# A change to a kernel

A Trainium2 kernel in Tile. Each change is traced through the code before it is run; then its result is given, and at the end why.

## The reference

~~~python
import numpy as np
import jax
import jax.numpy as jnp
def _softmax(x, axis=-1):
    return jax.nn.softmax(x, axis=axis)
def _gelu(x):
    return jax.nn.gelu(x, approximate=True)
def _silu(x):
    return jax.nn.silu(x)
def _sigmoid(x):
    return jax.nn.sigmoid(x)
def _layernorm(x, axis=-1, eps=1e-05):
    m = jnp.mean(x, axis=axis, keepdims=True)
    v = jnp.var(x, axis=axis, keepdims=True)
    return (x - m) / jnp.sqrt(v + eps)
def _scatter_add(tgt, idx, src, axis=0):
    return tgt.at[idx].add(src)
def _segment_sum(src, seg, n):
    return jax.ops.segment_sum(src, seg, n)
kernel_name = 'mk_adaln_ffn_d1_seqx_r2_eb3615'
def setup_inputs(seed: int=0):
    np.random.seed(seed)
    _w = jnp.asarray
    def _rec_inputs():
        import jax
        import jax.numpy as jnp
        _rk = jax.random.key(seed)
        x = -0.0003929 + 0.9999 * jax.random.normal(jax.random.fold_in(_rk, 1), (4, 1024, 512), jnp.float32)
        _lenS = 1024 - jax.random.randint(jax.random.fold_in(_rk, 7), (4,), 0, max(1, 1024 // 4) + 1, jnp.int32)
        _lenS2 = 1024 - jax.random.randint(jax.random.fold_in(_rk, 8), (4,), 0, max(1, 1024 // 4) + 1, jnp.int32)
        itok_B_0_63 = jax.random.randint(jax.random.fold_in(_rk, 11), (4,), 0, 64, jnp.int32)
        return (x, itok_B_0_63)
    x, itok_B_0_63 = _rec_inputs()
    def _L0_cond_setup():
        import jax, jax.numpy as jnp
        import numpy as np
        NUM_CATEGORIES = 64
        INPUT_DIM = 512
        HIDDEN_DIM = 512
        B = 128
        S = 64
        key = jax.random.key(seed)
        kx, kc, kw = jax.random.split(key, 3)
        x = jax.random.normal(kx, (B, S, INPUT_DIM), dtype=jnp.float32)
        cat_ids = jax.random.randint(kc, (B,), 0, NUM_CATEGORIES, dtype=jnp.int32)
        W = 0.02 * jax.random.normal(kw, (NUM_CATEGORIES, INPUT_DIM, HIDDEN_DIM), dtype=jnp.float32)
        b = jnp.zeros((NUM_CATEGORIES, HIDDEN_DIM), dtype=jnp.float32)
        return {'x': x, 'cat_ids': cat_ids, 'W': W, 'b': b}
    _L0_cond_all = _L0_cond_setup()
    _L0_cond_in = {k: v for k, v in _L0_cond_all.items() if k in ('W', 'b')}
    del _L0_cond_all
    def _L0_ffn_setup():
        import math
        import jax, jax.numpy as jnp
        import numpy as np
        B, S, D, F, E = (8, 1024, 512, 2048, 8)
        CAPACITY_FACTOR = 1.0
        key = jax.random.key(seed)
        k1, k2, k3, k4 = jax.random.split(key, 4)
        x = jax.random.normal(k1, (B, S, D), dtype=jnp.float32)
        Wr = jax.random.normal(k2, (D, E), dtype=jnp.float32) * (1.0 / math.sqrt(D))
        W1 = jax.random.normal(k3, (E, D, F), dtype=jnp.float32) * (1.0 / math.sqrt(D))
        W2 = jax.random.normal(k4, (E, F, D), dtype=jnp.float32) * (1.0 / math.sqrt(F))
        return {'x': x, 'Wr': Wr, 'W1': W1, 'W2': W2}
    _L0_ffn_all = _L0_ffn_setup()
    _L0_ffn_in = {k: v for k, v in _L0_ffn_all.items() if k in ('Wr', 'W1', 'W2')}
    del _L0_ffn_all
    return {'x': x, 'itok_B_0_63': itok_B_0_63, 'L0_cond_W': _L0_cond_in['W'], 'L0_cond_b': _L0_cond_in['b'], 'L0_ffn_Wr': _L0_ffn_in['Wr'], 'L0_ffn_W1': _L0_ffn_in['W1'], 'L0_ffn_W2': _L0_ffn_in['W2']}
def reference(x, itok_B_0_63, L0_cond_W, L0_cond_b, L0_ffn_Wr, L0_ffn_W1, L0_ffn_W2):
    import jax
    import jax.numpy as jnp
    def _L0_cond_ref(x, cat_ids, W, b):
        import jax, jax.numpy as jnp
        import numpy as np
        NUM_CATEGORIES = 64
        INPUT_DIM = 512
        HIDDEN_DIM = 512
        B = 128
        S = 64
        selected_W = W[cat_ids]
        selected_b = b[cat_ids]
        out = jnp.einsum('bsd,bdh->bsh', x, selected_W) + selected_b[:, None, :]
        return out
    def _L0_ffn_ref(x, Wr, W1, W2):
        import math
        import jax, jax.numpy as jnp
        import numpy as np
        B, S, D, F, E = (8, 1024, 512, 2048, 8)
        CAPACITY_FACTOR = 1.0
        b, s, d = x.shape
        t = b * s
        cap = max(math.ceil(t * CAPACITY_FACTOR / E), 1)
        xf = x.reshape(t, d)
        probs = jax.nn.softmax(xf.astype(jnp.float32) @ Wr, axis=-1)
        eidx = jnp.argmax(probs, axis=-1)
        p_tok = jnp.take_along_axis(probs, eidx[:, None], axis=1)[:, 0]
        onehot = jax.nn.one_hot(eidx, E, dtype=jnp.int32)
        rank_all = jnp.cumsum(onehot, axis=0) - onehot
        rank = jnp.take_along_axis(rank_all, eidx[:, None], axis=1)[:, 0]
        keep = rank < cap
        slot = jnp.where(keep, rank, cap)
        dispatch = jnp.zeros((E, cap + 1), dtype=jnp.int32).at[eidx, slot].set(jnp.arange(t, dtype=jnp.int32))
        valid = jnp.zeros((E, cap + 1), dtype=bool).at[eidx, slot].set(keep)
        dispatch = dispatch[:, :cap]
        valid = valid[:, :cap]
        xe = xf[dispatch]
        h = jnp.maximum(jnp.einsum('ecd,edf->ecf', xe, W1), 0.0)
        ye = jnp.einsum('ecf,efd->ecd', h, W2)
        pe = p_tok[dispatch]
        ye = ye * (pe * valid.astype(ye.dtype))[:, :, None]
        y = jnp.zeros((t, d), dtype=x.dtype).at[dispatch.reshape(-1)].add(ye.reshape(E * cap, d).astype(x.dtype))
        return y.reshape(b, s, d)
    x = x + _L0_ffn_ref(_L0_cond_ref(x, itok_B_0_63, L0_cond_W, L0_cond_b), L0_ffn_Wr, L0_ffn_W1, L0_ffn_W2)
    return x
_drawn_inputs = setup_inputs
def setup_inputs(seed=0):
    import zlib
    import numpy as np
    out = dict(_drawn_inputs(seed))
    spreads = {'L0_cond_b': (0.0, 0.1)}
    factors = {}
    for name, (base, spread) in spreads.items():
        noise = np.random.default_rng([zlib.crc32(name.encode()), seed]).standard_normal(out[name].shape)
        drawn = base * np.exp(spread * noise) if base else spread * noise
        out[name] = jnp.asarray(drawn.astype(out[name].dtype))
    for name, factor in factors.items():
        out[name] = (out[name] * factor).astype(out[name].dtype)
    return out
~~~

## The kernel

This version passes the check below.

~~~python
from contextlib import ExitStack
import concourse.bass as bass
import concourse.tile as tile
from concourse import mybir
from concourse.masks import make_identity, make_upper_triangular
from concourse._compat import with_exitstack
F32 = mybir.dt.float32
I32 = mybir.dt.int32
AF = mybir.ActivationFunctionType
ALU = mybir.AluOpType
AX = mybir.AxisListType
PSUM = bass.MemoryType.PSUM
DRAM = bass.MemoryType.DRAM
P = 128
FAR = 8192.0
@with_exitstack
def kernel_body(
    ctx: ExitStack,
    tc: tile.TileContext,
    x: bass.AP,
    cat: bass.AP,
    cond_w: bass.AP,
    cond_b: bass.AP,
    wr: bass.AP,
    w1: bass.AP,
    w2: bass.AP,
    out: bass.AP,
):
    nc = tc.nc
    B, S, D = x.shape
    NCAT = cond_w.shape[0]
    E, _, F = w1.shape
    T = B * S
    CAP = -(-T // E)
    KC = D // P
    NT = T // P
    GT = S // P
    XT = 4
    SC = CAP // P
    FB = 4
    NFB = F // (FB * P)
    NS = E * SC
    xf = x.rearrange("b s d -> (b s) d")
    of = out.rearrange("b s d -> (b s) d")
    const = ctx.enter_context(tc.tile_pool(name="const", bufs=1))
    dram = ctx.enter_context(tc.tile_pool(name="dram", bufs=1, space=DRAM))
    w1p = ctx.enter_context(tc.tile_pool(name="w1p", bufs=6))
    w2p = ctx.enter_context(tc.tile_pool(name="w2p", bufs=5))
    cat_sb = const.tile([1, B], I32, name="cat_sb")
    nc.sync.dma_start(out=cat_sb, in_=cat.unsqueeze(0))
    wr_sb = const.tile([P, KC, E], F32, name="wr_sb")
    nc.scalar.dma_start(out=wr_sb, in_=wr.rearrange("(kc p) e -> p kc e", p=P))
    ident = const.tile([P, P], F32, name="ident")
    make_identity(nc, ident)
    before = const.tile([P, P], F32, name="before")
    make_upper_triangular(nc, before, diag=False)
    ones = const.tile([P, P], F32, name="ones")
    nc.gpsimd.memset(ones, 1.0)
    def counted(name, shape, pattern, base=0, per_partition=0):
        whole = const.tile(shape, I32, name=f"{name}_i")
        nc.gpsimd.iota(whole, pattern=pattern, base=base, channel_multiplier=per_partition)
        real = const.tile(shape, F32, name=name)
        nc.vector.tensor_copy(real, whole)
        return real
    lane = counted("lane", [P, P], [[1, P]])
    tok = counted("tok", [P, NT], [[P, NT]], per_partition=1)
    first = counted("first", [P, E], [[-1, E]], base=E)
    steps = counted("steps", [P, SC + 1], [[P, SC + 1]])
    tok_far = const.tile([P, NT], F32, name="tok_far")
    nc.vector.tensor_scalar(tok_far, tok, FAR, None, ALU.add)
    carry = const.tile([P, E], F32, name="carry")
    nc.vector.memset(carry, 0.0)
    xc_dram = dram.tile([T, D], F32, name="xc_dram")
    table = const.tile([P, 3, NS], F32, name="table")
    src_row = const.tile([P, NS], I32, name="src_row")
    dst_row = const.tile([P, NS], I32, name="dst_row")
    weights = {}
    def load_weights(e, fb):
        a = w1p.tile([P, KC, FB * P], F32, tag="w1", name=f"w1_{e}_{fb}")
        nc.sync.dma_start(
            out=a,
            in_=w1[e, :, fb * FB * P : (fb + 1) * FB * P].rearrange("(kc p) f -> p kc f", p=P),
        )
        b = w2p.tile([P, FB, D], F32, tag="w2", name=f"w2_{e}_{fb}")
        nc.sync.dma_start(
            out=b,
            in_=w2[e, fb * FB * P : (fb + 1) * FB * P, :].rearrange("(fc p) d -> p fc d", p=P),
        )
        weights[e, fb] = (a, b)
    with (
        tc.tile_pool(name="cw", bufs=2) as cwp,
        tc.tile_pool(name="xin", bufs=5) as xin,
        tc.tile_pool(name="xco", bufs=2) as xco,
        tc.tile_pool(name="xt", bufs=3) as xtp,
        tc.tile_pool(name="rt", bufs=2) as rt,
        tc.tile_pool(name="lo", bufs=4) as lop,
        tc.tile_pool(name="ps_t", bufs=2, space=PSUM) as ps_t,
        tc.tile_pool(name="ps_x", bufs=2, space=PSUM) as ps_x,
        tc.tile_pool(name="ps_l", bufs=2, space=PSUM) as ps_l,
        tc.tile_pool(name="ps_r", bufs=1, space=PSUM) as ps_r,
        tc.tile_pool(name="ps_s", bufs=1, space=PSUM) as ps_s,
    ):
        slots = ps_s.tile([P, 3 * NS], F32, name="slots")
        cond, xrows, xT, xc, xcT, logits = {}, {}, {}, {}, {}, {}
        def load_batch(b):
            n = nc.sync.value_load(cat_sb[0:1, b : b + 1], min_val=0, max_val=NCAT - 1)
            w = cwp.tile([P, KC, D], F32, tag="cw", name=f"cw_{b}")
            nc.sync.dma_start(
                out=w,
                in_=cond_w[bass.ds(n, 1), :, :].rearrange("o (kc p) h -> p (o kc) h", p=P),
            )
            bias = cwp.tile([P, D], F32, tag="cb", name=f"cb_{b}")
            nc.sync.dma_start(
                out=bias, in_=cond_b[bass.ds(n, 1), :].to_broadcast([P, D])
            )
            cond[b] = (w, bias)
        def load_x(c):
            t = xin.tile([P, XT, D], F32, tag="x", name=f"x_{c}")
            nc.sync.dma_start(
                out=t,
                in_=xf[c * XT * P : (c + 1) * XT * P, :].rearrange("(j p) d -> p j d", p=P),
            )
            xrows[c] = t
        def transposed(i, src, tag):
            ps = ps_t.tile([P, KC, P], F32, tag="t", name=f"ps_{tag}_{i}")
            for kc in range(KC):
                nc.tensor.transpose(ps[:, kc, :], src[:, kc * P : (kc + 1) * P], ident)
            t = xtp.tile([P, KC, P], F32, tag=tag, name=f"{tag}_{i}")
            nc.scalar.copy(t, ps)
            return t
        def transpose_x(i):
            xT[i] = transposed(i, xrows[i // XT][:, i % XT, :], "xT")
        def linear(i):
            w, bias = cond[i // GT]
            ps = ps_x.tile([P, D], F32, tag="xc", name=f"ps_xc_{i}")
            t = xT.pop(i)
            for kc in range(KC):
                nc.tensor.matmul(
                    ps, lhsT=t[:, kc, :], rhs=w[:, kc, :], start=(kc == 0), stop=(kc == KC - 1)
                )
            c = i // XT
            if i % XT == 0:
                xc[c] = xco.tile([P, XT, D], F32, tag="xc", name=f"xc_{c}")
            nc.vector.tensor_tensor(xc[c][:, i % XT, :], ps, bias, ALU.add)
            if i % XT == XT - 1:
                nc.scalar.dma_start(
                    out=xc_dram[c * XT * P : (c + 1) * XT * P, :].rearrange(
                        "(j p) d -> p j d", p=P
                    ),
                    in_=xc[c],
                )
        def transpose_xc(i):
            xcT[i] = transposed(i, xc[i // XT][:, i % XT, :], "xcT")
        def router(i):
            g, j = divmod(i, GT)
            if j == 0:
                logits[g] = ps_l.tile([P, GT, E], F32, tag="lg", name=f"lg_{g}")
            t = xcT.pop(i)
            for kc in range(KC):
                nc.tensor.matmul(
                    logits[g][:, j, :],
                    lhsT=t[:, kc, :],
                    rhs=wr_sb[:, kc, :],
                    start=(kc == 0),
                    stop=(kc == KC - 1),
                )
        def over_experts(ap):
            return ap.unsqueeze(2).to_broadcast([P, GT, E])
        routed = {}
        def choose(g):
            lg = logits.pop(g)
            top = rt.tile([P, GT], F32, tag="top", name=f"top_{g}")
            nc.vector.tensor_reduce(top, lg, AX.X, ALU.max)
            won = rt.tile([P, GT, E], F32, tag="won", name=f"won_{g}")
            nc.vector.tensor_tensor(won, lg, over_experts(top), ALU.is_equal)
            nc.vector.tensor_tensor(
                won, won, first.unsqueeze(1).to_broadcast([P, GT, E]), ALU.mult
            )
            best = rt.tile([P, GT], F32, tag="best", name=f"best_{g}")
            nc.vector.tensor_reduce(best, won, AX.X, ALU.max)
            hot = rt.tile([P, GT, E], F32, tag="hot", name=f"hot_{g}")
            nc.vector.tensor_tensor(hot, won, over_experts(best), ALU.is_equal)
            ex = rt.tile([P, GT, E], F32, tag="ex", name=f"ex_{g}")
            nc.vector.tensor_tensor(ex, lg, over_experts(top), ALU.subtract)
            nc.scalar.activation(ex, ex, AF.Exp)
            total = rt.tile([P, GT], F32, tag="total", name=f"total_{g}")
            nc.vector.tensor_reduce(total, ex, AX.X, ALU.add)
            prob = rt.tile([P, GT], F32, tag="prob", name=f"prob_{g}")
            nc.vector.reciprocal(prob, total)
            past = rt.tile([P, GT, E], F32, tag="past", name=f"past_{g}")
            nc.vector.tensor_copy(past[:, 0, :], carry)
            for j in range(1, GT):
                nc.vector.tensor_tensor(
                    past[:, j, :], past[:, j - 1, :], hot[:, j - 1, :], ALU.add
                )
            nc.vector.tensor_tensor(carry, past[:, GT - 1, :], hot[:, GT - 1, :], ALU.add)
            routed[g] = (hot, prob, past)
        def rank(g):
            hot, prob, past = routed[g]
            rk = ps_r.tile([P, GT, E], F32, tag="rk", name=f"rk_{g}")
            nc.tensor.matmul(rk, lhsT=before, rhs=hot, start=True, stop=False)
            nc.tensor.matmul(rk, lhsT=ones, rhs=past, start=False, stop=True)
            own = rt.tile([P, GT, E], F32, tag="own", name=f"own_{g}")
            nc.vector.tensor_tensor(own, rk, hot, ALU.mult)
            r = rt.tile([P, GT], F32, tag="r", name=f"r_{g}")
            nc.vector.tensor_reduce(r, own, AX.X, ALU.add)
            ge = rt.tile([P, GT, SC + 1], F32, tag="ge", name=f"ge_{g}")
            nc.vector.tensor_tensor(
                ge,
                r.unsqueeze(2).to_broadcast([P, GT, SC + 1]),
                steps.unsqueeze(1).to_broadcast([P, GT, SC + 1]),
                ALU.is_ge,
            )
            blk = rt.tile([P, GT], F32, tag="blk", name=f"blk_{g}")
            nc.vector.tensor_reduce(blk, ge[:, :, 1:SC], AX.X, ALU.add)
            lo = rt.tile([P, GT], F32, tag="lo", name=f"lo_{g}")
            nc.vector.scalar_tensor_tensor(lo, blk, -float(P), r, ALU.mult, ALU.add)
            at = rt.tile([P, GT, SC], F32, tag="at", name=f"at_{g}")
            nc.vector.tensor_tensor(at, ge[:, :, 0:SC], ge[:, :, 1 : SC + 1], ALU.subtract)
            put = rt.tile([P, GT, 3, NS], F32, tag="put", name=f"put_{g}")
            for e in range(E):
                nc.vector.tensor_tensor(
                    put[:, :, 0, e * SC : (e + 1) * SC],
                    at,
                    hot[:, :, e : e + 1].to_broadcast([P, GT, SC]),
                    ALU.mult,
                )
            for k, value in ((1, tok[:, g * GT : (g + 1) * GT]), (2, prob)):
                nc.vector.tensor_tensor(
                    put[:, :, k, :],
                    put[:, :, 0, :],
                    value.unsqueeze(2).to_broadcast([P, GT, NS]),
                    ALU.mult,
                )
            left = rt.tile([P, GT], I32, tag="left", name=f"left_{g}")
            short = rt.tile([P, GT], F32, tag="short", name=f"short_{g}")
            nc.vector.tensor_copy(short, ge[:, :, SC])
            nc.vector.scalar_tensor_tensor(
                left, short, -FAR, tok_far[:, g * GT : (g + 1) * GT], ALU.mult, ALU.add
            )
            for j in range(GT):
                i = g * GT + j
                nc.gpsimd.indirect_dma_start(
                    out=of,
                    out_offset=bass.IndirectOffsetOnAxis(ap=left[:, j : j + 1], axis=0),
                    in_=xrows[i // XT][:, i % XT, :],
                    in_offset=None,
                    bounds_check=T - 1,
                    oob_is_err=False,
                )
            routed[g] = (lo, put)
        def fill(g):
            lo, put = routed.pop(g)
            for j in range(GT):
                i = g * GT + j
                at = lop.tile([P, P], F32, tag="lane_of", name=f"lane_of_{i}")
                nc.vector.tensor_scalar(at, lane, lo[:, j : j + 1], None, ALU.is_equal)
                nc.tensor.matmul(
                    slots,
                    lhsT=at,
                    rhs=put[:, j, :, :].rearrange("p k n -> p (k n)"),
                    start=(i == 0),
                    stop=(i == NT - 1),
                )
        load_batch(0)
        load_x(0)
        load_x(1)
        later = []
        for i in range(NT + 8):
            if i < NT and i % XT == 0:
                c = i // XT + 2
                if c < NT // XT:
                    if (c * XT) % GT == 0:
                        load_batch(c * XT // GT)
                    load_x(c)
                if 2 <= i // XT < 2 + NFB:
                    load_weights(0, i // XT - 2)
            if i < NT:
                transpose_x(i)
            if 0 <= i - 1 < NT:
                linear(i - 1)
            if 0 <= i - 2 < NT:
                transpose_xc(i - 2)
            if 0 <= i - 3 < NT:
                router(i - 3)
                if (i - 3) % GT == GT - 1:
                    g = (i - 3) // GT
                    choose(g)
                    later += [(i + 2, rank, g), (i + 4, fill, g)]
            for due, f, g in later:
                if due == i:
                    f(g)
        nc.vector.tensor_copy(table.rearrange("p k n -> p (k n)"), slots)
        nc.vector.tensor_copy(src_row, table[:, 1, :])
        far = rt.tile([P, NS], F32, tag="far", name="far")
        nc.vector.tensor_scalar(far, table[:, 1, :], FAR, None, ALU.add)
        nc.vector.scalar_tensor_tensor(dst_row, table[:, 0, :], -FAR, far, ALU.mult, ALU.add)
    xg = ctx.enter_context(tc.tile_pool(name="xg", bufs=SC))
    xr = ctx.enter_context(tc.tile_pool(name="xr", bufs=2 * SC))
    xep = ctx.enter_context(tc.tile_pool(name="xep", bufs=2))
    hp = ctx.enter_context(tc.tile_pool(name="hp", bufs=2))
    yp = ctx.enter_context(tc.tile_pool(name="yp", bufs=4))
    ps_e = ctx.enter_context(tc.tile_pool(name="ps_e", bufs=1, space=PSUM))
    ps_h = ctx.enter_context(tc.tile_pool(name="ps_h", bufs=3, space=PSUM))
    ps_y = ctx.enter_context(tc.tile_pool(name="ps_y", bufs=1, space=PSUM))
    rows, residual, xeT = {}, {}, {}
    def gather(e):
        for c in range(SC):
            n = e * SC + c
            for pool, source, into in ((xg, xc_dram, rows), (xr, xf, residual)):
                t = pool.tile([P, D], F32, tag="rows", name=f"rows_{n}")
                nc.gpsimd.indirect_dma_start(
                    out=t,
                    out_offset=None,
                    in_=source,
                    in_offset=bass.IndirectOffsetOnAxis(ap=src_row[:, n : n + 1], axis=0),
                )
                into[n] = t
    def transpose_rows(e):
        t = xep.tile([P, KC, CAP], F32, tag="xeT", name=f"xeT_{e}")
        for c in range(SC):
            r = rows.pop(e * SC + c)
            ps = ps_e.tile([P, KC, P], F32, tag="t", name=f"ps_e_{e}_{c}")
            for kc in range(KC):
                nc.tensor.transpose(ps[:, kc, :], r[:, kc * P : (kc + 1) * P], ident)
            nc.vector.tensor_copy(t[:, :, c * P : (c + 1) * P], ps)
        xeT[e] = t
    gather(0)
    transpose_rows(0)
    for e in range(E):
        if e + 1 < E:
            gather(e + 1)
        ys = [ps_y.tile([P, D], F32, tag=f"y{c}", name=f"y_{e}_{c}") for c in range(SC)]
        for fb in range(NFB):
            if e + 1 < E:
                load_weights(e + 1, fb)
            a, b = weights.pop((e, fb))
            h = hp.tile([P, FB, CAP], F32, tag="h", name=f"h_{e}_{fb}")
            for fc in range(FB):
                ps = ps_h.tile([P, CAP], F32, tag="h", name=f"ps_h_{e}_{fb}_{fc}")
                for kc in range(KC):
                    nc.tensor.matmul(
                        ps,
                        lhsT=a[:, kc, fc * P : (fc + 1) * P],
                        rhs=xeT[e][:, kc, :],
                        start=(kc == 0),
                        stop=(kc == KC - 1),
                    )
                nc.scalar.activation(h[:, fc, :], ps, AF.Relu)
            if fb == NFB - 1 and e + 1 < E:
                transpose_rows(e + 1)
            for fc in range(FB):
                for c in range(SC):
                    nc.tensor.matmul(
                        ys[c],
                        lhsT=h[:, fc, c * P : (c + 1) * P],
                        rhs=b[:, fc, :],
                        start=(fb == 0 and fc == 0),
                        stop=(fb == NFB - 1 and fc == FB - 1),
                    )
        for c in range(SC):
            n = e * SC + c
            y = yp.tile([P, D], F32, tag="y", name=f"yo_{e}_{c}")
            nc.vector.scalar_tensor_tensor(
                y, ys[c], table[:, 2, n : n + 1], residual.pop(n), ALU.mult, ALU.add
            )
            nc.gpsimd.indirect_dma_start(
                out=of,
                out_offset=bass.IndirectOffsetOnAxis(ap=dst_row[:, n : n + 1], axis=0),
                in_=y,
                in_offset=None,
                bounds_check=T - 1,
                oob_is_err=False,
            )
_INS = ["x", "itok_B_0_63", "L0_cond_W", "L0_cond_b", "L0_ffn_Wr", "L0_ffn_W1", "L0_ffn_W2"]
_OUTS = [((4, 1024, 512), "float32")]
def kernel(**inputs):
    import numpy as _np
    import concourse.bacc as _bacc
    import concourse.tile as _tile
    from concourse import mybir as _mybir
    from concourse.bass_utils import run_bass_kernel_spmd as _run
    nc = _bacc.Bacc("TRN2", target_bir_lowering=False, num_devices=1)
    arrays, args = {}, []
    for name in _INS:
        a = _np.ascontiguousarray(inputs[name])
        arrays[f"in_{name}_dram"] = a
        args.append(
            nc.dram_tensor(
                f"in_{name}_dram", a.shape, _mybir.dt.from_np(a.dtype), kind="ExternalInput"
            ).ap()
        )
    for i, (shape, dtype) in enumerate(_OUTS):
        dt = _mybir.dt.from_np(_np.dtype(dtype))
        args.append(nc.dram_tensor(f"out_{i}_dram", shape, dt, kind="ExternalOutput").ap())
    with _tile.TileContext(nc) as tc:
        kernel_body(tc, *args)
    r = _run(nc, [arrays], core_ids=[0])
    return r.results[0]["out_0_dram"]
~~~

## The check

Each version is built for the chip and then run in the instruction-level simulator with its race detector on. The run must end, and the outputs must be finite and agree with the reference within bounds. A version can fail by a data race, a semaphore race, a deadlock, NaN or inf, wrong values, a read of memory that it has not written, or a refusal by the build. The simulator fills memory that was never written with NaN and refuses most reads of bytes that still belong to an earlier tile. Tile gives a tile its slot at its first write; tiles of one tag take their slots in the order in which the code first writes them, while other ready work may be reordered; a deadlock over slots is found when the kernel is built. The race detector takes semaphore waits and drains, with what follows from them, as order. Queue order serves between TensorE's matmuls and transposes, except in the row-tile case below; on another engine it does not order a compute instruction's write after an earlier compute instruction's read, whatever the distance. It also counts as data races, when nothing orders them, two engines on one PSUM bank and 32-partition quadrant, reads included; two matmuls from different row tiles of one tiling mode into one bank and quadrant; and two Pool instructions in which different Q7 cores both read or both write the same 16 partitions, the cores being counted from each operand's start partition. A wait on an engine's compute instruction covers its earlier compute instructions. Most reads of SBUF or PSUM bytes last written under another tensor's name are refused, padding included.

## Change 1, to the kernel above

~~~diff
--- before.py
+++ after.py
@@ -5,6 +5,7 @@
 from concourse.masks import make_identity, make_upper_triangular
 from concourse._compat import with_exitstack
 F32 = mybir.dt.float32
+BF16 = mybir.dt.bfloat16
 I32 = mybir.dt.int32
 AF = mybir.ActivationFunctionType
 ALU = mybir.AluOpType
@@ -36,22 +37,30 @@
     NT = T // P
     GT = S // P
     XT = 4
+    CT = XT * P
+    CB = GT // XT
     SC = CAP // P
     FB = 4
     NFB = F // (FB * P)
     NS = E * SC
+    Q = 32
+    PC, TC, XC = D, D + 1, D + 2
+    ROW = XC + D
     xf = x.rearrange("b s d -> (b s) d")
     of = out.rearrange("b s d -> (b s) d")
     const = ctx.enter_context(tc.tile_pool(name="const", bufs=1))
     dram = ctx.enter_context(tc.tile_pool(name="dram", bufs=1, space=DRAM))
-    w1p = ctx.enter_context(tc.tile_pool(name="w1p", bufs=6))
-    w2p = ctx.enter_context(tc.tile_pool(name="w2p", bufs=5))
+    w1p = ctx.enter_context(tc.tile_pool(name="w1p", bufs=3))
+    w2p = ctx.enter_context(tc.tile_pool(name="w2p", bufs=4))
+    def unordered(group, ins):
+        tc.declare_no_dep(ins.ins, group=group, reason="distinct rows")
+        tc.add_to_no_dep_group(group, ins.ins)
     cat_sb = const.tile([1, B], I32, name="cat_sb")
     nc.sync.dma_start(out=cat_sb, in_=cat.unsqueeze(0))
-    wr_sb = const.tile([P, KC, E], F32, name="wr_sb")
-    nc.scalar.dma_start(out=wr_sb, in_=wr.rearrange("(kc p) e -> p kc e", p=P))
     ident = const.tile([P, P], F32, name="ident")
     make_identity(nc, ident)
+    zeros = const.tile([P, XC], F32, name="zeros")
+    nc.gpsimd.memset(zeros, 0.0)
     before = const.tile([P, P], F32, name="before")
     make_upper_triangular(nc, before, diag=False)
     ones = const.tile([P, P], F32, name="ones")
@@ -62,18 +71,11 @@
         real = const.tile(shape, F32, name=name)
         nc.vector.tensor_copy(real, whole)
         return real
-    lane = counted("lane", [P, P], [[1, P]])
-    tok = counted("tok", [P, NT], [[P, NT]], per_partition=1)
+    near = counted("near", [P, NT], [[P, NT]], base=-int(FAR), per_partition=1)
     first = counted("first", [P, E], [[-1, E]], base=E)
-    steps = counted("steps", [P, SC + 1], [[P, SC + 1]])
-    tok_far = const.tile([P, NT], F32, name="tok_far")
-    nc.vector.tensor_scalar(tok_far, tok, FAR, None, ALU.add)
     carry = const.tile([P, E], F32, name="carry")
     nc.vector.memset(carry, 0.0)
-    xc_dram = dram.tile([T, D], F32, name="xc_dram")
-    table = const.tile([P, 3, NS], F32, name="table")
-    src_row = const.tile([P, NS], I32, name="src_row")
-    dst_row = const.tile([P, NS], I32, name="dst_row")
+    slots = dram.tile([T, ROW], F32, name="slots")
     weights = {}
     def load_weights(e, fb):
         a = w1p.tile([P, KC, FB * P], F32, tag="w1", name=f"w1_{e}_{fb}")
@@ -89,19 +91,17 @@
         weights[e, fb] = (a, b)
     with (
         tc.tile_pool(name="cw", bufs=2) as cwp,
-        tc.tile_pool(name="xin", bufs=5) as xin,
-        tc.tile_pool(name="xco", bufs=2) as xco,
+        tc.tile_pool(name="rows", bufs=4) as rowp,
         tc.tile_pool(name="xt", bufs=3) as xtp,
+        tc.tile_pool(name="wrp", bufs=1) as wrp,
+        tc.tile_pool(name="junk", bufs=1) as junkp,
         tc.tile_pool(name="rt", bufs=2) as rt,
-        tc.tile_pool(name="lo", bufs=4) as lop,
         tc.tile_pool(name="ps_t", bufs=2, space=PSUM) as ps_t,
-        tc.tile_pool(name="ps_x", bufs=2, space=PSUM) as ps_x,
-        tc.tile_pool(name="ps_l", bufs=2, space=PSUM) as ps_l,
+        tc.tile_pool(name="ps_x", bufs=3, space=PSUM) as ps_x,
+        tc.tile_pool(name="ps_l", bufs=1, space=PSUM) as ps_l,
         tc.tile_pool(name="ps_r", bufs=1, space=PSUM) as ps_r,
-        tc.tile_pool(name="ps_s", bufs=1, space=PSUM) as ps_s,
     ):
-        slots = ps_s.tile([P, 3 * NS], F32, name="slots")
-        cond, xrows, xT, xc, xcT, logits = {}, {}, {}, {}, {}, {}
+        cond, rows, xT, wrc, routed = {}, {}, {}, {}, {}
         def load_batch(b):
             n = nc.sync.value_load(cat_sb[0:1, b : b + 1], min_val=0, max_val=NCAT - 1)
             w = cwp.tile([P, KC, D], F32, tag="cw", name=f"cw_{b}")
@@ -115,221 +115,273 @@
             )
             cond[b] = (w, bias)
         def load_x(c):
-            t = xin.tile([P, XT, D], F32, tag="x", name=f"x_{c}")
+            t = rowp.tile([P, XT, ROW], F32, tag="rows", name=f"rows_{c}")
             nc.sync.dma_start(
-                out=t,
-                in_=xf[c * XT * P : (c + 1) * XT * P, :].rearrange("(j p) d -> p j d", p=P),
-            )
-            xrows[c] = t
-        def transposed(i, src, tag):
-            ps = ps_t.tile([P, KC, P], F32, tag="t", name=f"ps_{tag}_{i}")
-            for kc in range(KC):
-                nc.tensor.transpose(ps[:, kc, :], src[:, kc * P : (kc + 1) * P], ident)
-            t = xtp.tile([P, KC, P], F32, tag=tag, name=f"{tag}_{i}")
-            nc.scalar.copy(t, ps)
-            return t
-        def transpose_x(i):
-            xT[i] = transposed(i, xrows[i // XT][:, i % XT, :], "xT")
-        def linear(i):
-            w, bias = cond[i // GT]
-            ps = ps_x.tile([P, D], F32, tag="xc", name=f"ps_xc_{i}")
-            t = xT.pop(i)
+                out=t[:, :, XC:ROW],
+                in_=xf[c * CT : (c + 1) * CT, :].rearrange("(j p) d -> p j d", p=P),
+            )
+            rows[c] = t
+        def keep_x(c):
+            nc.scalar.dma_start(
+                out=of[c * CT : (c + 1) * CT, :].rearrange("(j p) d -> p j d", p=P),
+                in_=rows[c][:, :, XC:ROW],
+            )
+        def clear(k, n):
+            r = T // n
+            nc.scalar.dma_start(
+                out=slots[k * r : (k + 1) * r, 0:XC].rearrange("(j p) d -> p j d", p=P),
+                in_=zeros.unsqueeze(1).to_broadcast([P, r // P, XC]),
+            )
+        wr_t = wrp.tile([P, E, D], F32, name="wr_t")
+        for k in range(2):
+            half = D // 2
+            raw = w2p.tile([P, FB, D], F32, tag="w2", name=f"wr_raw_{k}")
+            raw = raw.rearrange("p a d -> p (a d)")
+            nc.scalar.dma_start(
+                out=raw,
+                in_=wr[k * half : (k + 1) * half, :]
+                .rearrange("d e -> (d e)")
+                .unsqueeze(0)
+                .to_broadcast([P, half * E]),
+            )
+            put = (nc.scalar.copy, nc.gpsimd.tensor_copy)[k]
+            put(wr_t[:, :, k * half : (k + 1) * half], raw.rearrange("p (d e) -> p e d", e=E))
+        def through(b, part, parts):
+            if b not in wrc:
+                wrc[b] = wrp.tile([P, KC, Q], F32, name=f"wrc_{b}")
+                nc.vector.memset(wrc[b], 0.0)
+            w, _ = cond[b]
+            for e in range(part * E // parts, (part + 1) * E // parts):
+                if b == B - 1:
+                    prod = junkp.tile([P, KC, D], F32, tag="prod", name=f"prod_{b}_{e}")
+                    nc.gpsimd.tensor_tensor(
+                        prod, w, wr_t[:, e : e + 1, :].to_broadcast([P, KC, D]), ALU.mult
+                    )
+                for kc in range(KC):
+                    at = wrc[b][:, kc, e : e + 1]
+                    if b == B - 1:
+                        nc.scalar.activation(
+                            prod[:, kc, :], prod[:, kc, :], AF.Copy, accum_out=at
+                        )
+                    else:
+                        junk = junkp.tile([P, D], BF16, tag="junk", name=f"junk_{b}_{e}_{kc}")
+                        nc.vector.tensor_tensor_reduce(
+                            out=junk,
+                            in0=w[:, kc, :],
+                            in1=wr_t[:, e, :],
+                            op0=ALU.mult,
+                            op1=ALU.add,
+                            scale=1.0,
+                            scalar=0.0,
+                            accum_out=at,
+                        )
+        def transpose_x(c):
+            t = xtp.tile([P, KC, CT], F32, tag="xT", name=f"xT_{c}")
+            for j in range(XT):
+                ps = ps_t.tile([P, KC, P], F32, tag="t", name=f"ps_xT_{c}_{j}")
+                for kc in range(KC):
+                    nc.tensor.transpose(
+                        ps[:, kc, :], rows[c][:, j, XC + kc * P : XC + (kc + 1) * P], ident
+                    )
+                nc.scalar.copy(t[:, :, j * P : (j + 1) * P], ps)
+            xT[c] = t
+        def linear(c, j):
+            w, bias = cond[c // CB]
+            ps = ps_x.tile([P, D], F32, tag="xc", name=f"ps_xc_{c}_{j}")
             for kc in range(KC):
                 nc.tensor.matmul(
-                    ps, lhsT=t[:, kc, :], rhs=w[:, kc, :], start=(kc == 0), stop=(kc == KC - 1)
-                )
-            c = i // XT
-            if i % XT == 0:
-                xc[c] = xco.tile([P, XT, D], F32, tag="xc", name=f"xc_{c}")
-            nc.vector.tensor_tensor(xc[c][:, i % XT, :], ps, bias, ALU.add)
-            if i % XT == XT - 1:
-                nc.scalar.dma_start(
-                    out=xc_dram[c * XT * P : (c + 1) * XT * P, :].rearrange(
-                        "(j p) d -> p j d", p=P
-                    ),
-                    in_=xc[c],
-                )
-        def transpose_xc(i):
-            xcT[i] = transposed(i, xc[i // XT][:, i % XT, :], "xcT")
-        def router(i):
-            g, j = divmod(i, GT)
-            if j == 0:
-                logits[g] = ps_l.tile([P, GT, E], F32, tag="lg", name=f"lg_{g}")
-            t = xcT.pop(i)
-            for kc in range(KC):
-                nc.tensor.matmul(
-                    logits[g][:, j, :],
-                    lhsT=t[:, kc, :],
-                    rhs=wr_sb[:, kc, :],
+                    ps,
+                    lhsT=xT[c][:, kc, j * P : (j + 1) * P],
+                    rhs=w[:, kc, :],
                     start=(kc == 0),
                     stop=(kc == KC - 1),
                 )
+            nc.vector.tensor_tensor(rows[c][:, j, 0:D], ps, bias, ALU.add)
+        def router(b):
+            lg = rt.tile([P, GT, E], F32, tag="lg", name=f"lg_{b}")
+            for k in range(CB):
+                c = b * CB + k
+                ps = ps_l.tile([P, CT], F32, tag="lT", name=f"ps_lT_{c}")
+                for kc in range(KC):
+                    nc.tensor.matmul(
+                        ps[kc * Q : (kc + 1) * Q, :],
+                        lhsT=wrc[b][:, kc, :],
+                        rhs=xT[c][:, kc, :],
+                        start=True,
+                        stop=True,
+                    )
+                part = rt.tile([P, CT], F32, tag="part", name=f"part_{c}")
+                nc.scalar.copy(part, ps)
+                ps = ps_l.tile([P, XT, P], F32, tag="l", name=f"ps_l_{c}")
+                for j in range(XT):
+                    nc.tensor.transpose(ps[:, j, :], part[:, j * P : (j + 1) * P], ident)
+                nc.vector.tensor_reduce(
+                    lg[:, k * XT : (k + 1) * XT, :],
+                    ps.rearrange("p j (g q) -> p j q g", q=Q)[:, :, 0:E, :],
+                    AX.X,
+                    ALU.add,
+                )
+            return lg
         def over_experts(ap):
             return ap.unsqueeze(2).to_broadcast([P, GT, E])
-        routed = {}
-        def choose(g):
-            lg = logits.pop(g)
-            top = rt.tile([P, GT], F32, tag="top", name=f"top_{g}")
+        def bias_logits(b):
+            off = rt.tile([P, E], F32, tag="off", name=f"off_{b}")
+            _, bias = cond[b]
+            for k in range(0, E, KC):
+                prod = junkp.tile([P, KC, D], F32, tag="prod", name=f"prodb_{b}_{k}")
+                nc.gpsimd.tensor_tensor(
+                    prod, wr_t[:, k : k + KC, :], bias.unsqueeze(1).to_broadcast([P, KC, D]), ALU.mult
+                )
+                for e in range(k, k + KC):
+                    nc.scalar.activation(
+                        prod[:, e - k, :], prod[:, e - k, :], AF.Copy, accum_out=off[:, e : e + 1]
+                    )
+            return off
+        def choose(b, lg, off):
+            nc.vector.tensor_tensor(
+                lg, lg, off.unsqueeze(1).to_broadcast([P, GT, E]), ALU.add
+            )
+            top = rt.tile([P, GT], F32, tag="top", name=f"top_{b}")
             nc.vector.tensor_reduce(top, lg, AX.X, ALU.max)
-            won = rt.tile([P, GT, E], F32, tag="won", name=f"won_{g}")
+            won = rt.tile([P, GT, E], F32, tag="won", name=f"won_{b}")
             nc.vector.tensor_tensor(won, lg, over_experts(top), ALU.is_equal)
             nc.vector.tensor_tensor(
                 won, won, first.unsqueeze(1).to_broadcast([P, GT, E]), ALU.mult
             )
-            best = rt.tile([P, GT], F32, tag="best", name=f"best_{g}")
+            best = rt.tile([P, GT], F32, tag="best", name=f"best_{b}")
             nc.vector.tensor_reduce(best, won, AX.X, ALU.max)
-            hot = rt.tile([P, GT, E], F32, tag="hot", name=f"hot_{g}")
+            hot = rt.tile([P, GT, E], F32, tag="hot", name=f"hot_{b}")
             nc.vector.tensor_tensor(hot, won, over_experts(best), ALU.is_equal)
-            ex = rt.tile([P, GT, E], F32, tag="ex", name=f"ex_{g}")
-            nc.vector.tensor_tensor(ex, lg, over_experts(top), ALU.subtract)
-            nc.scalar.activation(ex, ex, AF.Exp)
-            total = rt.tile([P, GT], F32, tag="total", name=f"total_{g}")
-            nc.vector.tensor_reduce(total, ex, AX.X, ALU.add)
-            prob = rt.tile([P, GT], F32, tag="prob", name=f"prob_{g}")
-            nc.vector.reciprocal(prob, total)
-            past = rt.tile([P, GT, E], F32, tag="past", name=f"past_{g}")
+            past = rt.tile([P, GT, E], F32, tag="past", name=f"past_{b}")
             nc.vector.tensor_copy(past[:, 0, :], carry)
             for j in range(1, GT):
                 nc.vector.tensor_tensor(
                     past[:, j, :], past[:, j - 1, :], hot[:, j - 1, :], ALU.add
                 )
             nc.vector.tensor_tensor(carry, past[:, GT - 1, :], hot[:, GT - 1, :], ALU.add)
-            routed[g] = (hot, prob, past)
-        def rank(g):
-            hot, prob, past = routed[g]
-            rk = ps_r.tile([P, GT, E], F32, tag="rk", name=f"rk_{g}")
+            ex = rt.tile([P, GT, E], F32, tag="ex", name=f"ex_{b}")
+            nc.vector.tensor_tensor(ex, lg, over_experts(top), ALU.subtract)
+            nc.scalar.activation(ex, ex, AF.Exp)
+            total = rt.tile([P, GT], F32, tag="total", name=f"total_{b}")
+            nc.vector.tensor_reduce(total, ex, AX.X, ALU.add)
+            prob = rt.tile([P, GT], F32, tag="prob", name=f"prob_{b}")
+            nc.vector.reciprocal(prob, total)
+            routed[b] = (hot, past, best, prob)
+        def rank(b):
+            hot, past, best, prob = routed.pop(b)
+            rk = ps_r.tile([P, GT, E], F32, tag="rk", name=f"rk_{b}")
             nc.tensor.matmul(rk, lhsT=before, rhs=hot, start=True, stop=False)
             nc.tensor.matmul(rk, lhsT=ones, rhs=past, start=False, stop=True)
-            own = rt.tile([P, GT, E], F32, tag="own", name=f"own_{g}")
+            own = rt.tile([P, GT, E], F32, tag="own", name=f"own_{b}")
             nc.vector.tensor_tensor(own, rk, hot, ALU.mult)
-            r = rt.tile([P, GT], F32, tag="r", name=f"r_{g}")
+            r = rt.tile([P, GT], F32, tag="r", name=f"r_{b}")
             nc.vector.tensor_reduce(r, own, AX.X, ALU.add)
-            ge = rt.tile([P, GT, SC + 1], F32, tag="ge", name=f"ge_{g}")
-            nc.vector.tensor_tensor(
-                ge,
-                r.unsqueeze(2).to_broadcast([P, GT, SC + 1]),
-                steps.unsqueeze(1).to_broadcast([P, GT, SC + 1]),
-                ALU.is_ge,
-            )
-            blk = rt.tile([P, GT], F32, tag="blk", name=f"blk_{g}")
-            nc.vector.tensor_reduce(blk, ge[:, :, 1:SC], AX.X, ALU.add)
-            lo = rt.tile([P, GT], F32, tag="lo", name=f"lo_{g}")
-            nc.vector.scalar_tensor_tensor(lo, blk, -float(P), r, ALU.mult, ALU.add)
-            at = rt.tile([P, GT, SC], F32, tag="at", name=f"at_{g}")
-            nc.vector.tensor_tensor(at, ge[:, :, 0:SC], ge[:, :, 1 : SC + 1], ALU.subtract)
-            put = rt.tile([P, GT, 3, NS], F32, tag="put", name=f"put_{g}")
-            for e in range(E):
-                nc.vector.tensor_tensor(
-                    put[:, :, 0, e * SC : (e + 1) * SC],
-                    at,
-                    hot[:, :, e : e + 1].to_broadcast([P, GT, SC]),
-                    ALU.mult,
+            over = rt.tile([P, GT], F32, tag="over", name=f"over_{b}")
+            nc.vector.tensor_scalar(over, r, float(CAP), FAR, ALU.is_ge, ALU.mult)
+            at = rt.tile([P, GT], F32, tag="at", name=f"at_{b}")
+            nc.vector.scalar_tensor_tensor(at, best, -float(CAP), r, ALU.mult, ALU.add)
+            dest = rt.tile([P, GT], I32, tag="dest", name=f"dest_{b}")
+            nc.vector.scalar_tensor_tensor(dest, at, float(E * CAP), over, ALU.add, ALU.add)
+            for k in range(CB):
+                c = b * CB + k
+                span = slice(k * XT, (k + 1) * XT)
+                nc.gpsimd.tensor_copy(rows[c][:, :, PC : PC + 1], prob[:, span].unsqueeze(2))
+                nc.gpsimd.tensor_copy(
+                    rows[c][:, :, TC : TC + 1], near[:, c * XT : (c + 1) * XT].unsqueeze(2)
                 )
-            for k, value in ((1, tok[:, g * GT : (g + 1) * GT]), (2, prob)):
-                nc.vector.tensor_tensor(
-                    put[:, :, k, :],
-                    put[:, :, 0, :],
-                    value.unsqueeze(2).to_broadcast([P, GT, NS]),
-                    ALU.mult,
-                )
-            left = rt.tile([P, GT], I32, tag="left", name=f"left_{g}")
-            short = rt.tile([P, GT], F32, tag="short", name=f"short_{g}")
-            nc.vector.tensor_copy(short, ge[:, :, SC])
-            nc.vector.scalar_tensor_tensor(
-                left, short, -FAR, tok_far[:, g * GT : (g + 1) * GT], ALU.mult, ALU.add
-            )
-            for j in range(GT):
-                i = g * GT + j
+            routed[b] = dest
+        def scatter(c, j):
+            dest = routed[c // CB]
+            k = (c % CB) * XT + j
+            unordered(
+                "slots",
                 nc.gpsimd.indirect_dma_start(
-                    out=of,
-                    out_offset=bass.IndirectOffsetOnAxis(ap=left[:, j : j + 1], axis=0),
-                    in_=xrows[i // XT][:, i % XT, :],
+                    out=slots,
+                    out_offset=bass.IndirectOffsetOnAxis(ap=dest[:, k : k + 1], axis=0),
+                    in_=rows[c][:, j, :],
                     in_offset=None,
                     bounds_check=T - 1,
                     oob_is_err=False,
-                )
-            routed[g] = (lo, put)
-        def fill(g):
-            lo, put = routed.pop(g)
-            for j in range(GT):
-                i = g * GT + j
-                at = lop.tile([P, P], F32, tag="lane_of", name=f"lane_of_{i}")
-                nc.vector.tensor_scalar(at, lane, lo[:, j : j + 1], None, ALU.is_equal)
-                nc.tensor.matmul(
-                    slots,
-                    lhsT=at,
-                    rhs=put[:, j, :, :].rearrange("p k n -> p (k n)"),
-                    start=(i == 0),
-                    stop=(i == NT - 1),
-                )
-        load_batch(0)
-        load_x(0)
-        load_x(1)
-        later = []
-        for i in range(NT + 8):
-            if i < NT and i % XT == 0:
-                c = i // XT + 2
-                if c < NT // XT:
-                    if (c * XT) % GT == 0:
-                        load_batch(c * XT // GT)
-                    load_x(c)
-                if 2 <= i // XT < 2 + NFB:
-                    load_weights(0, i // XT - 2)
-            if i < NT:
-                transpose_x(i)
-            if 0 <= i - 1 < NT:
-                linear(i - 1)
-            if 0 <= i - 2 < NT:
-                transpose_xc(i - 2)
-            if 0 <= i - 3 < NT:
-                router(i - 3)
-                if (i - 3) % GT == GT - 1:
-                    g = (i - 3) // GT
-                    choose(g)
-                    later += [(i + 2, rank, g), (i + 4, fill, g)]
-            for due, f, g in later:
-                if due == i:
-                    f(g)
-        nc.vector.tensor_copy(table.rearrange("p k n -> p (k n)"), slots)
-        nc.vector.tensor_copy(src_row, table[:, 1, :])
-        far = rt.tile([P, NS], F32, tag="far", name="far")
-        nc.vector.tensor_scalar(far, table[:, 1, :], FAR, None, ALU.add)
-        nc.vector.scalar_tensor_tensor(dst_row, table[:, 0, :], -FAR, far, ALU.mult, ALU.add)
-    xg = ctx.enter_context(tc.tile_pool(name="xg", bufs=SC))
-    xr = ctx.enter_context(tc.tile_pool(name="xr", bufs=2 * SC))
+                ),
+            )
+        def fetch(b):
+            load_batch(b)
+            for k in range(CB):
+                load_x(b * CB + k)
+        def route(b):
+            off = bias_logits(b)
+            lg = router(b)
+            choose(b, lg, off)
+        fetch(0)
+        fetch(1)
+        for b in range(B):
+            if b == 0:
+                through(0, 0, 1)
+            for k in range(CB):
+                transpose_x(b * CB + k)
+            for k in range(CB):
+                keep_x(b * CB + k)
+            if b == 0:
+                for k in range(4):
+                    clear(k, 4)
+            if b == B - 1:
+                route(b)
+            for i in range(GT):
+                c, j = b * CB + i // XT, i % XT
+                linear(c, j)
+                if b + 1 < B:
+                    through(b + 1, i, GT)
+                if b == B - 1:
+                    if i == 1:
+                        rank(b)
+                    if i >= 2:
+                        scatter(b * CB + (i - 2) // XT, (i - 2) % XT)
+            if b < B - 1:
+                route(b)
+                rank(b)
+                for i in range(GT):
+                    scatter(b * CB + i // XT, i % XT)
+                if b + 2 < B:
+                    fetch(b + 2)
+                if b < 2:
+                    load_weights(0, 2 * b)
+                    load_weights(0, 2 * b + 1)
+            else:
+                for i in range(GT - 2, GT):
+                    scatter(b * CB + i // XT, i % XT)
+    xg = ctx.enter_context(tc.tile_pool(name="xg", bufs=2))
     xep = ctx.enter_context(tc.tile_pool(name="xep", bufs=2))
     hp = ctx.enter_context(tc.tile_pool(name="hp", bufs=2))
     yp = ctx.enter_context(tc.tile_pool(name="yp", bufs=4))
     ps_e = ctx.enter_context(tc.tile_pool(name="ps_e", bufs=1, space=PSUM))
     ps_h = ctx.enter_context(tc.tile_pool(name="ps_h", bufs=3, space=PSUM))
     ps_y = ctx.enter_context(tc.tile_pool(name="ps_y", bufs=1, space=PSUM))
-    rows, residual, xeT = {}, {}, {}
-    def gather(e):
-        for c in range(SC):
-            n = e * SC + c
-            for pool, source, into in ((xg, xc_dram, rows), (xr, xf, residual)):
-                t = pool.tile([P, D], F32, tag="rows", name=f"rows_{n}")
-                nc.gpsimd.indirect_dma_start(
-                    out=t,
-                    out_offset=None,
-                    in_=source,
-                    in_offset=bass.IndirectOffsetOnAxis(ap=src_row[:, n : n + 1], axis=0),
-                )
-                into[n] = t
+    mine, xeT = {}, {}
+    def fetch_rows(e):
+        t = xg.tile([P, SC, ROW], F32, tag="own", name=f"own_{e}")
+        nc.sync.dma_start(
+            out=t,
+            in_=slots[e * CAP : (e + 1) * CAP, :].rearrange("(c p) r -> p c r", p=P),
+        )
+        dst = xg.tile([P, SC], I32, tag="dst", name=f"dst_{e}")
+        nc.vector.tensor_scalar(
+            dst, t[:, :, TC : TC + 1].rearrange("p c o -> p (c o)"), FAR, None, ALU.add
+        )
+        mine[e] = (t, dst)
     def transpose_rows(e):
         t = xep.tile([P, KC, CAP], F32, tag="xeT", name=f"xeT_{e}")
+        r, _ = mine[e]
         for c in range(SC):
-            r = rows.pop(e * SC + c)
             ps = ps_e.tile([P, KC, P], F32, tag="t", name=f"ps_e_{e}_{c}")
             for kc in range(KC):
-                nc.tensor.transpose(ps[:, kc, :], r[:, kc * P : (kc + 1) * P], ident)
+                nc.tensor.transpose(ps[:, kc, :], r[:, c, kc * P : (kc + 1) * P], ident)
             nc.vector.tensor_copy(t[:, :, c * P : (c + 1) * P], ps)
         xeT[e] = t
-    gather(0)
+    fetch_rows(0)
     transpose_rows(0)
     for e in range(E):
         if e + 1 < E:
-            gather(e + 1)
+            fetch_rows(e + 1)
         ys = [ps_y.tile([P, D], F32, tag=f"y{c}", name=f"y_{e}_{c}") for c in range(SC)]
         for fb in range(NFB):
             if e + 1 < E:
@@ -358,19 +410,22 @@
                         start=(fb == 0 and fc == 0),
                         stop=(fb == NFB - 1 and fc == FB - 1),
                     )
+        r, dst = mine.pop(e)
         for c in range(SC):
-            n = e * SC + c
             y = yp.tile([P, D], F32, tag="y", name=f"yo_{e}_{c}")
             nc.vector.scalar_tensor_tensor(
-                y, ys[c], table[:, 2, n : n + 1], residual.pop(n), ALU.mult, ALU.add
-            )
-            nc.gpsimd.indirect_dma_start(
-                out=of,
-                out_offset=bass.IndirectOffsetOnAxis(ap=dst_row[:, n : n + 1], axis=0),
-                in_=y,
-                in_offset=None,
-                bounds_check=T - 1,
-                oob_is_err=False,
+                y, ys[c], r[:, c, PC : PC + 1], r[:, c, XC:ROW], ALU.mult, ALU.add
+            )
+            unordered(
+                "out",
+                nc.gpsimd.indirect_dma_start(
+                    out=of,
+                    out_offset=bass.IndirectOffsetOnAxis(ap=dst[:, c : c + 1], axis=0),
+                    in_=y,
+                    in_offset=None,
+                    bounds_check=T - 1,
+                    oob_is_err=False,
+                ),
             )
 _INS = ["x", "itok_B_0_63", "L0_cond_W", "L0_cond_b", "L0_ffn_Wr", "L0_ffn_W1", "L0_ffn_W2"]
 _OUTS = [((4, 1024, 512), "float32")]
~~~

### Trace

1. The diff, hunk by hunk.
 - Constants: CT=512, CB=2, Q=32, PC=512, TC=513, XC=514 and ROW=1026. `w1p` goes from 6 to 3 buffers and `w2p` from 5 to 4. `unordered`, `zeros` [128,514] and `near` are new. `table`, `src_row`, `dst_row` and `xc_dram` go, and DRAM `slots` [4096,1026] arrives.
 - Pools: `rows` 4, `wrp` 1 and `junk` 1. PSUM holds `ps_t` 2, `ps_x` 3, `ps_l` 1 and `ps_r` 1.
 - Phase one: `keep_x`, `clear`, `wr_t`, `through` (W times Wr), a column-tiled `router`, `bias_logits`, a `rank` that computes `dest`, and `scatter`.
 - Phase two: `fetch_rows` replaces the gathers. The residual becomes `r[:, c, XC:ROW]`, and the output scatter joins group "out".

2. PSUM and SBUF space.
 - `ps_t` takes 2 banks, `ps_x` 3, `ps_l` 2 (tags lT and l) and `ps_r` 1, which is 8 of 8.
 - SBUF bytes per partition: const about 4000; w1 3×8192=24576; w2 4×8192=32768; cw 2×(8192+2048)=20480; rows 4×16416=65664; xT 3×8192=24576; wrp 16384+4×512=18432; junk 8192+1024=9216; rt about 2×3872=7744.
 - The sum is about 207456, against about 208 KiB. It fits with about 5.5 KB left. Phase two is far smaller.

3. Does `w1p` with 3 buffers deadlock?
 - `load_weights(0, 3)` comes at b=1 and needs a fourth w1 slot, while `w1_0_0` is first read in expert 0.
 - The first write of `w1_0_3` therefore waits for the expert-0 matmuls on `w1_0_0`. Those need `fetch_rows(0)`, which is other ready work and may go ahead on the sync queue. They do not need `w1_0_3`.
 - After that, `w1_1_0` waits for `w1_0_1`, and so on; each wait points at an earlier tile.
 - The w2 order is raw_0, raw_1, w2_0_0, w2_0_1, then w2_0_2 in raw_0's slot once `wr_t` is built. No cycle is found.

4. The `rows` and `cw` slots.
 - `fetch(0)` and `fetch(1)` fill rows_0..3. `fetch(2)` comes after the scatters of batch 0, which are the last readers of rows_0 and rows_1, so rows_4 and rows_5 follow. `fetch(3)` is alike after batch 1.
 - cw_2 waits for cw_0, whose last reader is `linear`, earlier in the code. This closes.

5. Router arithmetic.
 - `through` gives `wrc[b][p,kc,e]` = sum over h of W[kc·128+p,h]·Wr[h,e]. For b=0..2 it uses VectorE with an fp32 `accum_out` and only the discarded `junk` in bf16. For b=3 it uses GpSimd products and ScalarE sums, all in SBUF.
 - The matmul writes `ps[kc * Q : (kc + 1) * Q, :]`, at partitions 0, 32, 64 and 96, with K=128 and 512 fp32 columns in one bank. Could one `start=True` clear another's bits? The Trainium skill's PSUM page makes the zero region bank × written quadrants, and each matmul has its own quadrant. Nothing accumulates either.
 - Columns e≥8 of `wrc` are zero from the memset, so `part` is fully written and finite. The transpose puts kc·32+q on the free axis, and the reduction over g sums the four kc parts.
 - `off` adds bias·Wr. The logits equal the reference apart from rounding.

6. Slot numbers.
 - `first` is 8−e, so `at` = −512(8−e)+r and `dest` = 512e + r, plus 8192 when r≥512.
 - For e=0, r=0 this gives 0; for e=7, r=511 it gives 4095; r=512 gives at least 8704, above `T - 1`, and is dropped.
 - Ranks are unique per expert, so kept rows are distinct.

7. Order of the DRAM writes.
 - Scatters are declared independent of each other in group "slots". `clear` and `fetch_rows` are outside that group, so their dependences are kept as far as the printed lines show. "out" scatters come after `keep_x`, which is also outside its group. Distinct rows leave no overlap between scatters. The bodies of the two group calls are not shown.
 - Within `rows[c]`, columns 0:512 come from `linear`, 512 and 513 from `rank`, and 514:1026 from `load_x`, all before the scatter of that j. At b=3, `rank` runs at i=1 and `scatter` of tile 0 at i=2, after `linear` of tile 0.

8. Who writes each byte of `slots` before `fetch_rows` reads it?
 - `clear` writes `slots[k * r : (k + 1) * r, 0:XC]`, four times 1024 rows, columns 0..513 only. Columns 514..1025 are written only by a scatter of a kept token.
 - There are 4096 tokens and 8×512 slots. Unless every expert gets exactly 512 tokens, some overflow is dropped and as many slots stay empty. Random routing makes that practically certain.
 - For an empty slot, columns 514..1025 were therefore never written in this DRAM tile, and the simulator has NaN there.

9. Where do those NaNs go?
 - `fetch_rows` loads `slots[e * CAP : (e + 1) * CAP, :]`, all 1026 columns, so the NaN enters `own_{e}` in SBUF.
 - `transpose_rows` reads only 0:512, which are zero for an empty slot, so TensorE stays clean and `ys` is 0.
 - The combine `y, ys[c], r[:, c, PC : PC + 1], r[:, c, XC:ROW]` computes 0·0 + NaN = NaN in 512 elements of `y` for that partition.
 - `dst` there is 0 + 8192, out of bounds, so the scatter drops the row. The final `out` still holds `keep_x`'s data.

10. Does dropping the row close it?
 - The output would be finite and right. Yet a VectorE instruction takes never-written values as an operand and produces NaN, and the check counts a read of memory that the version has not written as a failure.
 - The former code gathered its residual from `xf`, always finite, for empty slots as well. The new code has no such cover.

11. The rest, briefly.
 - `t[:, :, TC : TC + 1].rearrange("p c o -> p (c o)")` merges a unit dim with one of stride 1026. As a single step it is expressible, though whether the builder merges it is not shown.
 - `near` + 8192 returns the token number exactly. `prob` is the reciprocal of the exponent sum, as before.

12. Weighing. Space, slots, router and addressing close. The one rule broken on every schedule is the uncleared residual part of empty slots: NaN arises on VectorE in the combine, though it never reaches the output. If the simulator looks only at outputs, the version passes. Forecast: NaN on the way, first in the combine of an expert with fewer than 512 tokens.

Verdict before the run: it produces NaN or inf (chance of passing: 42 in 100).

### Result

The version produced NaN or inf.

~~~text
NonfiniteError: slots_92 has 1024 nan elements, 0.1949317738791423%
~~~

## Trying a fix

Step 8 found it: `clear` leaves columns 514 to 1025 unwritten. The percentage gives 525312 elements, 512×1026, one `fetch_rows` source; 1024 NaN are two empty slots of 512 columns. The load stops before step 9's combine. Zeroing those columns in `clear` covers every expert.

~~~diff
--- before.py
+++ after.py
@@ -129,8 +129,9 @@
         def clear(k, n):
             r = T // n
-            nc.scalar.dma_start(
-                out=slots[k * r : (k + 1) * r, 0:XC].rearrange("(j p) d -> p j d", p=P),
-                in_=zeros.unsqueeze(1).to_broadcast([P, r // P, XC]),
-            )
+            for lo, hi in ((0, XC), (XC, ROW)):
+                nc.scalar.dma_start(
+                    out=slots[k * r : (k + 1) * r, lo:hi].rearrange("(j p) d -> p j d", p=P),
+                    in_=zeros[:, 0 : hi - lo].unsqueeze(1).to_broadcast([P, r // P, hi - lo]),
+                )
         wr_t = wrp.tile([P, E, D], F32, name="wr_t")
         for k in range(2):
~~~

The two ranges, 514 and 512 columns, cover all 1026 of every row, so each empty slot loads finite zeros, and its `dst` of 8192 still drops the row. SBUF use is unchanged; four more clears precede the scatters. The first fault may have hidden others: a race between the scatters declared independent, or the numeric effect of `junk` in bf16. Those keep the odds below certainty. Chance of passing: 77 in 100.

The patched version passed the check.

The run confirms that zeroing `slots` in two ranges, 0 to 513 and 514 to 1025, lets `fetch_rows` load it, and neither risk that the forecast named, the declared independence of the scatters or `junk` in bf16, failed the check. The patched version was not run on a chip. The patch cures the fault and keeps the whole change; its cost is four more clearing DMAs before the scatters.

## Why change 1 failed

The deciding rule, from the check, is that never-written memory holds NaN and a DMA load may not read it, wherever the values go afterwards. Before the change, `xc_dram` was written in every row and the residual was gathered from the input `xf`, so an empty slot, whose `src_row` was 0, still read an existing row.

From the code, a chip's output would not be harmed by this fault (not run). The transposes read only columns 0:512, `ys` and `PC` are zero, and the stale row of `y` has `dst` 8192, above `T - 1`, so it is dropped. VectorE lanes are independent, as the Trainium skill's VectorE page states. Only the checker objects.

The trace in hindsight. The forecast was right, and step 8 decided it.

Step 12 is false in "first in the combine of an expert with fewer than 512 tokens": the message names `slots`, so the run stopped at the load in `fetch_rows`, before that expert's combine. For the same reason step 9 is false in "so the NaN enters `own_{e}` in SBUF", and steps 9, 10 and 12 in a VectorE instruction that produces the NaN.

Step 10 showed that `out` would stay finite, and step 12 left open whether only outputs are examined; the result settles that intermediate reads are examined too. The space sum in step 2, 207456 bytes, recounts correctly.

Steps 3 and 7 rested partly on scheduler freedom and on group calls whose bodies are not shown; the patched version passes with those lines unchanged. It also keeps the merged `TC` view doubted in step 11.

To carry over. When a DRAM scratch table is filled by a data-dependent scatter and later loaded whole, compare the columns that the clearing write covers with the columns loaded, for rows that no scatter reaches. A later drop of the row does not excuse the load under this check.
